# Normalized cross-attention, layer norm and a four-expert routed feed-forward layer

A Trainium2 kernel in raw Bass, and a series of changes to it. Each change is traced through the code, then its result is given.

The kernel handles 2,048 tokens as 16 units of 128 rows, each unit holding two heads, and runs attention with normalized queries and keys in a software pipeline over all five engines. Queries, keys and expert weights are split into a rounded part and a remainder, and the tensor engine sums their products in PSUM. After the residual and a second normalization, router logits decide which tokens each of four experts gathers, transforms with weights streamed in eight chunks, and scatters back. Attention buffers and expert buffers are allocated in two successive scopes, so they share the same SBUF bytes. Counting semaphores, most of them waited on with the unit or chunk number, order the engines and the DMAs.

## The inputs

The reference program's inputs, by name, type and shape:

~~~text
x: float32 [4, 512, 512]
ctx_2048: float32 [4, 512, 512]
L0_ffn_Wg: float32 [512, 4]
L0_ffn_bg: float32 [4]
L0_ffn_W1: float32 [4, 512, 2048]
L0_ffn_W2: float32 [4, 2048, 512]
~~~

## The kernel

This version passes the check below. Parts that the changes do not touch are left out, as marked.

~~~python
from contextlib import ExitStack
import concourse.bass as bass
from concourse import mybir
F32 = mybir.dt.float32
F32R = mybir.dt.float32r
BF16 = mybir.dt.bfloat16
U32 = mybir.dt.uint32
ALU = mybir.AluOpType
ACT = mybir.ActivationFunctionType
AX_X = mybir.AxisListType.X
P = 128
B, S, D = 4, 512, 512
HEADS = 8
DH = S // HEADS
ALPHA = 5.0
NORM_EPS2 = 1e-24
LN_EPS = 1e-5
N_TOK = B * S
UNITS = N_TOK // P
TT = D // P
E, H = 4, 2048
CAP = N_TOK // E
ST = CAP // P
KD = D // P
MT = H // P
CHUNK_M = 2
CHUNKS = MT // CHUNK_M
RAW_BUFS, SPLIT_BUFS = 2, 4
AHEAD = 2
XT_AT = 8
CW = CHUNK_M * P
HALF = KD * CW
KEY_LO, KEY_RANGE, WAYS, ROUNDS = -32.0, 64.0, 32, 6
KEY_MAX, KEY_MIN, KEY_BEND, KEY_SQUEEZE = 16.64, -87.3, 15.0, 8.0
KEY_OUT = -128.0
NO_SLOT = 4096.0
SIGNS = 2 * CAP
QUARTERS = 4
PAY = 5
NO_TOKEN = 2.0 * N_TOK
EARLY = UNITS - 2
C_IDENT, C_BEFORE, C_ONES, C_BLOCK, C_IOTA = (P * n for n in range(5))
C_KVEC = 5 * P
C_PICK = C_KVEC + 1
C_TOK = C_PICK + E
C_TIE = C_TOK + 2 * UNITS
C_OFFD = C_TIE + E * E
C_RESET = C_OFFD + E * E
C_ALL = C_RESET + E * 2 * UNITS
# ... lines 50 to 66 left out
    return c
def xattn_moe_kernel(nc, x, ctx_in, Wg, bg, W1, W2, consts, out):
    x_rows = x.rearrange("b s d -> (b s) d")
    c_rows = ctx_in.rearrange("b s d -> (b s) d")
    out_rows = out.rearrange("b s d -> (b s) d")
    x2n_dram = nc.dram_tensor("x2n_dram", (N_TOK, D), F32, kind="Internal").ap()
    with ExitStack() as stack:
        def sem(name):
            return stack.enter_context(nc.semaphore(name))
        def keep(name, shape, dt=F32):
            return stack.enter_context(nc.sbuf_tensor(name, shape, dt))
        cst = keep("cst", [P, C_ALL])
        wg = keep("wg", [P, KD, E])
        bgb = keep("bgb", [P, E])
        raw = [keep(f"raw{n}", [P, 2 * HALF]) for n in range(RAW_BUFS)]
        w_hi = [keep(f"w_hi{n}", [P, 2 * HALF], F32R) for n in range(SPLIT_BUFS)]
        w_lo = [keep(f"w_lo{n}", [P, 2 * HALF], F32R) for n in range(SPLIT_BUFS)]
        logits = keep("logits", [P, UNITS, E])
        cmp_a = keep("cmp_a", [P, UNITS, E, E])
        cmp_b = keep("cmp_b", [P, UNITS, E, E])
        rank = keep("rank", [P, UNITS, E])
        al = keep("al", [P, UNITS, E])
        margin = keep("margin", [P, UNITS, E])
        p_exp = keep("p_exp", [P, UNITS, E])
        p_sel = keep("p_sel", [P, UNITS, E])
        key = keep("key", [P, UNITS, E])
        key_b = keep("key_b", [P, UNITS, E])
        other = keep("other", [P, UNITS, E])
        clamped = keep("clamped", [P, UNITS, E])
        squeezed = keep("squeezed", [P, UNITS, E])
        bent = keep("bent", [P, UNITS, E])
        key_w = keep("key_w", [P, UNITS, E, WAYS])
# ... lines 99 to 130 left out
        idx_all = keep("idx_all", [P, E, ST], U32)
        prob_all = keep("prob_all", [P, E, ST])
        credit = keep("credit", [P, 1])
        ident = cst[:, C_IDENT:C_IDENT + P]
        with ExitStack() as phase:
            def att(name, shape, dt=F32):
                return phase.enter_context(nc.sbuf_tensor(name, shape, dt))
            x_all = att("x_all", [P, UNITS, D])
            c_sb = [att(f"c_sb{n}", [P, D]) for n in range(2)]
            c_sq = att("c_sq", [P, D])
            x_norm = att("x_norm", [P, D])
            x_sq = att("x_sq", [P, D])
            k_hl = [[att(f"k_hl{h}{n}", [P, D], F32R) for n in range(2)] for h in range(2)]
            q_f = att("q_f", [P, D])
            q_hh = [[att(f"q_hh{h}{n}", [P, D], F32R) for n in range(2)] for h in range(2)]
            q_lo = [att(f"q_lo{n}", [P, D], F32R) for n in range(2)]
            v_t = [att(f"v_t{n}", [P, TT, 4, DH]) for n in range(2)]
            prob = [[att(f"prob{h}{n}", [P, D]) for n in range(2)] for h in range(2)]
            o_sb = att("o_sb", [P, D])
            p_sum = att("p_sum", [P, D])
            p_inv = att("p_inv", [P, D])
            o_norm = att("o_norm", [P, D])
            x2n = [att(f"x2n{n}", [P, D]) for n in range(2)]
            x2n_t = att("x2n_t", [P, KD, P])
            stats = att("stats", [P, 6])
            mv = att("mv", [P, 2])
            var_e = att("var_e", [P, 1])
            rstd = att("rstd", [P, 1])
            pad = att("pad", [P, 1])
            pad2 = att("pad2", [P, 1])
            stats2 = att("stats2", [P, 6])
# ... lines 162 to 165 left out
            ss_max = att("ss_max", [P, 16])
            rnorm = [att(f"rnorm{n}", [P, 2, TT, 2]) for n in range(2)]
            wide_q = att("wide_q", [P, TT, 2, DH])
            power = att("power", [P, 16])
        with ExitStack() as phase:
            def ffn(name, shape, dt=F32):
                return phase.enter_context(nc.sbuf_tensor(name, shape, dt))
            xt_hi = ffn("xt_hi", [P, 2, KD, CAP], F32R)
            xt_lo = ffn("xt_lo", [P, 2, KD, CAP], F32R)
            x_got = ffn("x_got", [P, ST, D])
            o_got = ffn("o_got", [P, ST, D])
            h_f = [ffn(f"h_f{n}", [P, CAP]) for n in range(2)]
            h_hi = [ffn(f"h_hi{n}", [P, CAP], F32R) for n in range(2)]
            h_lo = [ffn(f"h_lo{n}", [P, CAP], F32R) for n in range(2)]
            onehot = [ffn(f"onehot{n}", [P, UNITS, P], BF16) for n in range(2)]
        four = stack.enter_context(nc.psum_tensor("four", [P, 4, 512], F32))
        two = [stack.enter_context(nc.psum_tensor(f"two{n}", [P, 512], F32)) for n in range(2)]
        bank_t = stack.enter_context(nc.psum_tensor("bank_t", [P, 512], F32))
        bank_m = stack.enter_context(nc.psum_tensor("bank_m", [P, 512], F32))
        s_ps, o_ps = four, two
        four_flat = four[:, :, :].rearrange("p a t -> p (a t)")
        acc_ps, z_ps = four, two
        ident_in = sem("ident_in")
        cst_in = sem("cst_in")
        wg_in = sem("wg_in")
        bg_in = sem("bg_in")
        bf_done = sem("bf_done")
        x_in = [sem(f"x_in{n}") for n in range(2)]
        c_in = [sem(f"c_in{n}") for n in range(2)]
        v_ones = sem("v_ones")
        power_set = sem("power_set")
        bn_done = sem("bn_done")
        mv_done = sem("mv_done")
        var_done = sem("var_done")
        rstd_done = sem("rstd_done")
        khi_done = sem("khi_done")
        k_half = sem("k_half")
        k_split = sem("k_split")
        xn_done = sem("xn_done")
        csq_done = sem("csq_done")
        xsq_done = sem("xsq_done")
        xt_done = sem("xt_done")
        ssq_done = sem("ssq_done")
        ssk_done = sem("ssk_done")
        ssq_floor = sem("ssq_floor")
        ssk_floor = sem("ssk_floor")
# ... lines 212 to 275 left out
        def number(u):
            return 2 * u[0] + u[1]
        def after(u):
            return (u[0], 1) if u[1] == 0 else (u[0] + 1, 0)
        def before(u):
            return (u[0], 0) if u[1] == 1 else (u[0] - 1, 1)
        def run_units(engine, unit):
            last = UNITS // 2 - 1
            unit((0, 0), 0, 3)
            unit((0, 1), 1, 3)
            unit((1, 0), 2, 3)
            with engine.Fori(1, last - 1) as h:
                unit((h, 1), 3, 3)
                unit((h + 1, 0), 3, 3)
            unit((last - 1, 1), 3, 2)
            unit((last, 0), 3, 1)
            unit((last, 1), 3, 0)
        def run_experts(engine, expert):
            with engine.Fori(0, E - 1) as e:
                expert(e, False)
            expert(E - 1, True)
        def raw_halves(n):
            return (raw[n][:, 0:HALF].rearrange("p (k c) -> p k c", k=KD),
                    raw[n][:, HALF:2 * HALF].rearrange("p (m d) -> p m d", m=CHUNK_M))
        @block.sync
        def _(sp):
            def load_x(u):
                n = number(u)
                sp.dma_start(x_all[:, bass.ds(n, 1), :],
                             x_rows[bass.ds(n * P, P), :].rearrange("p (a d) -> p a d", a=1)
                             ).then_inc(x_in[u[1]], 16)
            def load_c(u):
                sp.dma_start(c_sb[u[1]][:, :], c_rows[bass.ds(number(u) * P, P), :]).then_inc(c_in[u[1]], 16)
            def load_chunk(e, c):
                n = c % RAW_BUFS
                up, down = raw_halves(n)
                sp.dma_start(up, W1[bass.ds(e, 1), :, c * CW:(c + 1) * CW]
                             .rearrange("a (k p) c -> p (a k) c", p=P)).then_inc(raw_in[n], 16)
                sp.dma_start(down, W2[bass.ds(e, 1), c * CW:(c + 1) * CW, :]
                             .rearrange("a (m p) d -> p (a m) d", p=P)).then_inc(raw_in[n], 16)
# ... lines 316 to 323 left out
            def store_unit(u):
                n = number(u)
                sp.wait_ge(x2_done, n + 1)
                sp.dma_start(out_rows[bass.ds(n * P, P), :].rearrange("p (a d) -> p a d", a=1),
                             x_all[:, bass.ds(n, 1), :]).then_inc(x2_stored, 16)
                sp.wait_ge(x2n_done, n + 1)
                sp.dma_start(x2n_dram[bass.ds(n * P, P), :], x2n[u[1]][:, :]).then_inc(x2n_stored[u[1]], 16)
            def load_next(u):
                n = number(u)
                sp.wait_ge(xn_done, n - 1)
                load_x(u)
                sp.wait_ge(k_split, n - 1)
                sp.wait_ge(v_ready, n - 1)
                load_c(u)
# ... lines 338 to 352 left out
            def expert(e, last):
                for c in range(CHUNKS):
                    k = c + RAW_BUFS
                    if last and k >= CHUNKS:
                        break
                    sp.wait_ge(wlo_done, e * CHUNKS + c + 1)
                    load_chunk(e if k < CHUNKS else e + 1, k % CHUNKS)
            run_experts(sp, expert)
            sp.wait_ge(x2_stored, 16 * UNITS)
            for n in range(2):
                sp.wait_ge(x2n_stored[n], 16 * UNITS // 2)
            sp.wait_ge(scattered, 16 * ST * E)
        @block.gpsimd
        def _(pool):
            def inv_sqrt(dst, src, n):
                return nc.gpsimd.tensor_tensor(dst, src, power[:, 0:n], ALU.pow)
            nc.gpsimd.memset(power[:, :], -0.5).then_inc(power_set, 1)
            for n in range(2):
                nc.gpsimd.memset(v_t[n][:, :, 1:3, :], 1.0).then_inc(v_ones, 1)
            pool.wait_ge(power_set, 1)
            def prepare(u):
                pool.wait_ge(var_done, number(u) + 1)
                inv_sqrt(rstd[:, :], var_e[:, :], 1).then_inc(rstd_done, 1)
            def query_norms(u):
                pool.wait_ge(ssq_floor, number(u) + 1)
                inv_sqrt(rnorm[u[1]][:, 1, :, :].rearrange("p t h -> p (t h)"), ss_max[:, 8:16], 8
                         ).then_inc(rq_done, 1)
            def key_norms(u):
                pool.wait_ge(ssk_floor, number(u) + 1)
                inv_sqrt(rnorm[u[1]][:, 0, :, :].rearrange("p t h -> p (t h)"), ss_max[:, 0:8], 8
                         ).then_inc(rk_done, 1)
            def key_remainders(u, prepared):
                n = number(u)
                pool.wait_ge(khi_done, n + 1)
                if prepared:
# ... lines 388 to 390 left out
                for h in range(2):
                    if h == 1:
                        pool.wait_ge(k_half, n + 1)
                    ch = slice(DH * h, DH * (h + 1))
                    nc.gpsimd.tensor_tensor(k_hl[h][u[1]][DH * (1 - h):DH * (2 - h), :], c_sb[u[1]][ch, :],
                                            k_hl[h][u[1]][ch, :].bitcast(F32), ALU.subtract
                                            ).then_inc(k_split if h else k_half, 1)
                pool.wait_ge(k_split, n + 1)
            def finish(u):
                n = number(u)
                pool.wait_ge(var2_done, n + 1)
                inv_sqrt(rstd2[:, :], var2_e[:, :], 1).then_inc(rstd2_done, 1)
            prepare((0, 0))
            prepare((0, 1))
            query_norms((0, 0))
            key_remainders((0, 0), False)
            key_norms((0, 0))
            query_norms((0, 1))
# ... lines 409 to 422 left out
            def first_low(c):
                pool.wait_ge(whi_done, c + 1)
                nc.gpsimd.tensor_tensor(w_lo[c][:, :], raw[c][:, :], w_hi[c][:, :].bitcast(F32), ALU.subtract
                                        ).then_inc(wlo_done, 1)
            finish((UNITS // 2 - 1, 1))
            for c in range(AHEAD):
                first_low(c)
            pool.wait_ge(logit_done, UNITS)
            pool.wait_ge(x2_stored, 16 * UNITS)
            for n in range(2):
                pool.wait_ge(x2n_stored[n], 16 * UNITS // 2)
            nc.gpsimd.memset(x_got[:, :, :], 0.0).then_inc(got_clear, 1)
            nc.gpsimd.memset(o_got[:, :, :], 0.0).then_inc(got_clear, 1)
            pool.wait_ge(got_clear, 2)
            def gather_x(e):
                pool.wait_ge(idx_done, e + 1)
                for t in range(ST):
                    nc.gpsimd.indirect_dma_start(
                        x_got[:, t, :], None, x2n_dram,
                        bass.IndirectOffsetOnAxis(idx_all[:, e, t:t + 1], 0),
                        bounds_check=N_TOK - 1, oob_is_err=False).then_inc(x_gathered[t], 16)
            gather_x(0)
            for e in range(E):
# ... lines 446 to 450 left out
                for t in range(ST):
                    nc.gpsimd.indirect_dma_start(
                        o_got[:, t, :], None, out_rows,
                        bass.IndirectOffsetOnAxis(idx_all[:, e, t:t + 1], 0),
                        bounds_check=N_TOK - 1, oob_is_err=False).then_inc(o_gathered, 16)
                for t in range(ST):
                    pool.wait_ge(y_done, ST * (e + 1) + t + 1)
                    nc.gpsimd.indirect_dma_start(
                        out_rows, bass.IndirectOffsetOnAxis(idx_all[:, e, t:t + 1], 0), o_got[:, t, :], None,
                        bounds_check=N_TOK - 1, oob_is_err=False).then_inc(scattered, 16)
        @block.scalar
        def _(act):
            def square_queries(u, reused):
                n = number(u)
                act.wait_ge(xt_done, n + 1)
                if reused:
                    act.wait_ge(ssq_done, n)
                nc.scalar.activation(x_sq[:, :], bank_m[:, :], ACT.Square).then_inc(xsq_done, 1)
            def take_v(u, behind):
                n = number(u)
                act.wait_ge(v_ready, n + 1)
                if behind > 1:
                    act.wait_ge(pv_done, TT * (n - 1))
                nc.scalar.activation(v_t[u[1]][:, :, 0:4:3, :],
                                     bank_t[:, :].rearrange("p (t h d) -> p t h d", t=TT, h=2),
                                     ACT.Copy).then_inc(v_taken, 1)
                if behind:
                    act.wait_ge(ssk_done, n)
                nc.scalar.activation(c_sq[:, :], bank_t[:, :], ACT.Square).then_inc(csq_done, 1)
            def round_keys(u, reused):
                n = number(u)
                act.wait_ge(c_in[u[1]], 16 * (u[0] + 1))
                if reused:
                    act.wait_ge(scores_ready, TT * (n - 1))
                for h in range(2):
                    ch = slice(DH * h, DH * (h + 1))
                    last = nc.scalar.activation(k_hl[h][u[1]][ch, :], c_sb[u[1]][ch, :], ACT.Copy)
                last.then_inc(khi_done, 1)
            def repeat_queries(u):
                act.wait_ge(q_done, number(u) + 1)
                for h in range(2):
                    last = nc.scalar.activation(q_hh[h][u[1]][DH * (1 - h):DH * (2 - h), :],
                                                q_f[DH * h:DH * (h + 1), :], ACT.Copy)
                last.then_inc(q_twice, 1)
            def exponentials(u, t, reused):
                g = TT * number(u) + t
                act.wait_ge(scores_ready, g + 1)
                if reused:
                    act.wait_ge(pv_done, g - 1)
                for h in range(2):
                    last = nc.scalar.activation(prob[h][t % 2][:, :], s_ps[:, 2 * (t % 2) + h, :], ACT.Exp,
                                                scale=rnorm[u[1]][:, 0, t, h:h + 1])
                last.then_inc(exp_done, 1)
            def take_o(u, reused):
                n = number(u)
                act.wait_ge(pv_done, TT * (n + 1))
                if reused:
                    act.wait_ge(on_done, n)
                nc.scalar.activation(p_sum[0:DH, :], o_ps[0][DH:P, :], ACT.Copy)
                nc.scalar.activation(o_sb[0:DH, :], o_ps[0][0:DH, :], ACT.Copy).then_inc(o_taken[0], 1)
                nc.scalar.activation(p_sum[DH:P, :], o_ps[1][0:DH, :], ACT.Copy).then_inc(sum_taken, 1)
                nc.scalar.activation(o_sb[DH:P, :], o_ps[1][DH:P, :], ACT.Copy).then_inc(o_taken[1], 1)
            def take_x2t(u):
                act.wait_ge(x2t_ready, number(u) + 1)
                nc.scalar.activation(x2n_t[:, :, :], bank_t[:, :].rearrange("p (k t) -> p k t", k=KD),
                                     ACT.Copy).then_inc(x2t_taken, 1)
# ... lines 517 to 520 left out
            repeat_queries((0, 0))
            square_queries((0, 1), True)
            act.wait_ge(rk_done, 1)
            exponentials((0, 0), 0, False)
            def unit(u, behind, ahead):
                if ahead:
# ... lines 527 to 530 left out
                if behind > 1:
                    take_x2t(before(before(u)))
                exponentials(u, 2, True)
                if ahead:
                    repeat_queries(after(u))
                exponentials(u, 3, True)
                if ahead > 1:
                    square_queries(after(after(u)), True)
                if ahead:
                    act.wait_ge(rk_done, number(u) + 2)
                    exponentials(after(u), 0, True)
                take_o(u, behind > 0)
            run_units(act, unit)
            take_x2t((UNITS // 2 - 1, 0))
            def split_hi(e, c):
                act.wait_ge(raw_in[c % RAW_BUFS], 32 * ((CHUNKS // RAW_BUFS) * e + c // RAW_BUFS + 1))
                nc.scalar.activation(w_hi[c % SPLIT_BUFS][:, :], raw[c % RAW_BUFS][:, :], ACT.Copy
                                     ).then_inc(whi_done, 1)
            act.wait_ge(key_set, 1)
            nc.scalar.activation(key_w[:, 0:EARLY, :, :], key[:, 0:EARLY, :].unsqueeze(3)
                                 .broadcast_to([P, EARLY, E, WAYS]), ACT.Copy).then_inc(key_done, 1)
            for c in range(AHEAD):
                split_hi(0, c)
            def count_signs(r):
                act.wait_ge(thr_done, r + 1)
                nc.scalar.activation(junk_a[:, :], four_flat[:, 0:SIGNS], ACT.Sign, scale=-1.0, bias=thr[:, 0:1],
                                     accum_out=excess[:, :]).then_inc(signs_done, 1)
# ... lines 558 to 569 left out
            def expert(e, last):
                for m in range(MT):
# ... lines 572 to 575 left out
                    if m % CHUNK_M == 0:
                        c = m // CHUNK_M + AHEAD
                        if c < CHUNKS:
                            split_hi(e, c)
# ... lines 580 to 583 left out
        def _(dve):
            def statistics(u):
                n = number(u)
                dve.wait_ge(x_in[u[1]], 16 * (u[0] + 1))
                nc.vector.bn_stats(stats[:, :], x_all[:, bass.ds(n, 1), :].rearrange("p a d -> p (a d)")
                                   ).then_inc(bn_done, 1)
                dve.wait_ge(bn_done, n + 1)
                nc.vector.memset(pad[:, :], 0.0)
                nc.vector.bn_aggr(mv[:, :], stats[:, :]).then_inc(mv_done, 1)
                dve.wait_ge(mv_done, n + 1)
                nc.vector.tensor_scalar(var_e[:, :], mv[:, 1:2], LN_EPS, None, ALU.add).then_inc(var_done, 1)
            def normalize(u):
                n = number(u)
                dve.wait_ge(rstd_done, n + 1)
                nc.vector.tensor_scalar(x_norm[:, :], x_all[:, bass.ds(n, 1), :].rearrange("p a d -> p (a d)"),
                                        mv[:, 0:1], rstd[:, 0:1], ALU.subtract, ALU.mult).then_inc(xn_done, 1)
            def sum_query_squares(u):
                n = number(u)
                dve.wait_ge(xsq_done, n + 1)
                nc.vector.tensor_reduce(ss[:, 8:16], x_sq[:, :].rearrange("p (g d) -> p g d", d=DH), AX_X,
                                        ALU.add).then_inc(ssq_done, 1)
                dve.wait_ge(ssq_done, n + 1)
                nc.vector.tensor_scalar(ss_max[:, 8:16], ss[:, 8:16], NORM_EPS2, None, ALU.max
                                        ).then_inc(ssq_floor, 1)
            def sum_key_squares(u):
                n = number(u)
                dve.wait_ge(csq_done, n + 1)
                nc.vector.tensor_reduce(ss[:, 0:8], c_sq[:, :].rearrange("p (g d) -> p g d", d=DH), AX_X,
                                        ALU.add).then_inc(ssk_done, 1)
                dve.wait_ge(ssk_done, n + 1)
                nc.vector.tensor_scalar(ss_max[:, 0:8], ss[:, 0:8], NORM_EPS2, None, ALU.max
                                        ).then_inc(ssk_floor, 1)
            def take_logits(u):
                n = number(u)
                dve.wait_ge(logit_ready, n + 1)
                nc.vector.tensor_tensor(logits[:, bass.ds(n, 1), :].rearrange("p a e -> p (a e)"),
                                        bank_t[:, 0:E], bgb[:, :], ALU.add).then_inc(logit_done, 1)
            def queries(u, follow, reused):
                n = number(u)
                dve.wait_ge(rq_ready, n + 1)
                if reused:
                    dve.wait_ge(q_twice, n)
                nc.vector.scalar_tensor_tensor(q_f[:, :], x_norm[:, :], ALPHA, bank_m[:, :], ALU.mult, ALU.mult
                                               ).then_inc(q_done, 1)
                dve.wait_ge(q_done, n + 1)
                for h in range(2):
                    ch = slice(DH * h, DH * (h + 1))
                    last = nc.vector.tensor_copy(q_hh[h][u[1]][ch, :], q_f[ch, :])
                last.then_inc(qhi_done, 1)
                if follow is not None:
                    normalize(follow)
                dve.wait_ge(qhi_done, n + 1)
                for h in range(2):
                    ch = slice(DH * h, DH * (h + 1))
                    last = nc.vector.tensor_tensor(q_lo[u[1]][ch, :], q_f[ch, :],
                                                   q_hh[h][u[1]][ch, :].bitcast(F32), ALU.subtract)
                last.then_inc(q_split, 1)
            def widen_queries(u):
                dve.wait_ge(rq_done, number(u) + 1)
                nc.vector.tensor_copy(wide_q[:, :, :, :], rnorm[u[1]][:, 1, :, :].unsqueeze(3)
                                      .broadcast_to([P, TT, 2, DH])).then_inc(wq_done, 1)
            def invert_sums(u):
                n = number(u)
                dve.wait_ge(sum_taken, n + 1)
                nc.vector.reciprocal(p_inv[:, :], p_sum[:, :]).then_inc(inv_done, 1)
            def residual(u):
                n = number(u)
                xu = x_all[:, bass.ds(n, 1), :].rearrange("p a d -> p (a d)")
                dve.wait_ge(o_taken[1], n + 1)
                dve.wait_ge(inv_done, n + 1)
                nc.vector.tensor_tensor(o_norm[:, :], o_sb[:, :], p_inv[:, :], ALU.mult).then_inc(on_done, 1)
                dve.wait_ge(on_done, n + 1)
                nc.vector.tensor_tensor(xu, xu, o_norm[:, :], ALU.add).then_inc(x2_done, 1)
# ... lines 657 to 660 left out
                nc.vector.memset(pad[:, :], 0.0)
                nc.vector.bn_stats(stats2[:, :], xu).then_inc(bn2_done, 1)
                dve.wait_ge(bn2_done, n + 1)
                nc.vector.memset(pad2[:, :], 0.0)
                nc.vector.bn_aggr(mv2[:, :], stats2[:, :]).then_inc(mv2_done, 1)
                dve.wait_ge(mv2_done, n + 1)
                nc.vector.tensor_scalar(var2_e[:, :], mv2[:, 1:2], LN_EPS, None, ALU.add).then_inc(var2_done, 1)
            def normalize_x2(u, reused):
                n = number(u)
                xu = x_all[:, bass.ds(n, 1), :].rearrange("p a d -> p (a d)")
                dve.wait_ge(rstd2_done, n + 1)
                if reused:
                    dve.wait_ge(x2n_stored[u[1]], 16 * u[0])
                nc.vector.tensor_scalar(x2n[u[1]][:, :], xu, mv2[:, 0:1], rstd2[:, 0:1], ALU.subtract, ALU.mult
                                        ).then_inc(x2n_done, 1)
            statistics((0, 0))
            normalize((0, 0))
            statistics((0, 1))
            sum_query_squares((0, 0))
            widen_queries((0, 0))
            sum_key_squares((0, 0))
            queries((0, 0), None, False)
            normalize((0, 1))
            dve.wait_ge(cst_in, 16)
            dve.wait_ge(bg_in, 16)
            nc.vector.tensor_copy(before_b[:, :], cst[:, C_BEFORE:C_BEFORE + P]).then_inc(bf_done, 1)
            nc.vector.tensor_copy(ones_b[:, :], cst[:, C_ONES:C_ONES + P]).then_inc(bf_done, 1)
            nc.vector.tensor_copy(block_b[:, :], cst[:, C_BLOCK:C_BLOCK + P]).then_inc(bf_done, 1)
            for n in range(2):
                nc.vector.tensor_copy(parts[:, :, :, n], cst[:, C_TOK + n * UNITS:C_TOK + (n + 1) * UNITS]
                                      .unsqueeze(1).broadcast_to([P, E, UNITS])).then_inc(bf_done, 1)
# ... lines 692 to 694 left out
            def unit(u, behind, ahead):
                if behind:
                    invert_sums(before(u))
                if ahead:
                    sum_key_squares(after(u))
                    queries(after(u), after(after(u)) if ahead > 1 else None, True)
                if behind:
                    residual(before(u))
# ... lines 703 to 716 left out
            def put(ins):
                done[0] += 1
                ins.then_inc(step, 1)
            def link(ins):
                put(ins)
                dve.wait_ge(step, done[0])
# ... lines 723 to 757 left out
            statistics_x2(end)
            normalize_x2(end, True)
            early = EARLY * P
            dve.wait_ge(key_t, 1)
# ... lines 762 to 772 left out
            def part(n):
                return parts[:, :, :, n].rearrange("p e t -> p t e")
# ... lines 775 to 856 left out
            def one_hot(e, a, b):
                shape = [P, b - a, P]
                nc.vector.tensor_tensor(onehot[e % 2][:, a:b, :],
                                        cst[:, C_IOTA:C_IOTA + P].unsqueeze(1).broadcast_to(shape),
                                        s_lo[:, e, a:b].unsqueeze(2).broadcast_to(shape), ALU.is_equal
                                        ).then_inc(oh_done, 1)
            def payload(e):
                shape = [P, UNITS, ST]
                link(nc.vector.tensor_tensor(sel[:, e, :, :], s_hi[:, e, :].unsqueeze(2).broadcast_to(shape),
                                             cst[:, C_IOTA:C_IOTA + ST].unsqueeze(1).broadcast_to(shape),
                                             ALU.is_equal))
                nc.vector.tensor_tensor(pay[:, e, :, :, :], sel[:, e, :, :].unsqueeze(3).broadcast_to(shape + [PAY]),
                                        parts[:, e, :, :].unsqueeze(2).broadcast_to(shape + [PAY]), ALU.mult
                                        ).then_inc(pay_done, 1)
            def slots_of(e):
                got = four[:, e, 0:ST * PAY].rearrange("p (s c) -> p s c", c=PAY)
                dve.wait_ge(found_ready, e + 1)
                link(nc.vector.tensor_reduce(row[:, e, :], got[:, :, 0:2], AX_X, ALU.add))
                nc.vector.tensor_scalar(idx_all[:, e, :], row[:, e, :], NO_TOKEN, None, ALU.add).then_inc(idx_done, 1)
                nc.vector.tensor_reduce(prob_all[:, e, :], got[:, :, 2:PAY], AX_X, ALU.add).then_inc(prob_done, 1)
# ... lines 877 to 886 left out
            def split_lo(e, c):
                n = CHUNKS * e + c
                dve.wait_ge(whi_done, n + 1)
                nc.vector.tensor_tensor(w_lo[c % SPLIT_BUFS][:, :], raw[c % RAW_BUFS][:, :],
                                        w_hi[c % SPLIT_BUFS][:, :].bitcast(F32), ALU.subtract
                                        ).then_inc(wlo_done, 1)
            def split_tokens(e, t, parity):
                g = ST * e + t
                bank = (bank_t, bank_m)[t % 2][:, :].rearrange("p (a k t) -> p a k t", a=1, k=KD)
                hi = xt_hi[:, bass.ds(parity, 1), :, t * P:(t + 1) * P]
                lo = xt_lo[:, bass.ds(parity, 1), :, t * P:(t + 1) * P]
                dve.wait_ge(xt_ready, g + 1)
                nc.vector.tensor_copy(hi, bank).then_inc(xthi_done, 1)
                dve.wait_ge(xthi_done, g + 1)
                nc.vector.tensor_tensor(lo, bank, hi.bitcast(F32), ALU.subtract).then_inc(xt_split, 1)
            for t in range(ST):
                dve.wait_ge(xthi_done, t + 1)
# ... lines 904 to 912 left out
            def expert(e, last):
                for m in range(MT):
# ... lines 915 to 917 left out
                    if m % CHUNK_M == 0:
                        c = m // CHUNK_M + AHEAD
                        if c < CHUNKS:
                            split_lo(e, c)
# ... lines 922 to 930 left out
            run_experts(dve, expert)
        @block.tensor
        def _(pe):
            def transpose_queries(u):
                pe.wait_ge(xn_done, number(u) + 1)
                for t in range(TT):
                    last = nc.tensor.transpose(bank_m[:, t * P:(t + 1) * P], x_norm[:, t * P:(t + 1) * P], ident)
                last.then_inc(xt_done, 1)
            def values(u):
                pe.wait_ge(c_in[u[1]], 16 * (u[0] + 1))
                for t in range(TT):
                    last = nc.tensor.transpose(bank_t[:, t * P:(t + 1) * P], c_sb[u[1]][:, t * P:(t + 1) * P],
                                               ident)
                last.then_inc(v_ready, 1)
            def spread_queries(u):
                pe.wait_ge(wq_done, number(u) + 1)
                for t in range(TT):
                    last = nc.tensor.transpose(bank_m[:, t * P:(t + 1) * P],
                                               wide_q[:, t, :, :].rearrange("p h d -> p (h d)"), ident)
                last.then_inc(rq_ready, 1)
            def scores(u, t, reused):
                if reused:
                    pe.wait_ge(exp_done, TT * number(u) + t - 1)
                for h in range(2):
                    ch = slice(DH * h, DH * (h + 1))
                    keys = slice(t * P, (t + 1) * P)
                    bank = s_ps[:, 2 * (t % 2) + h, :]
                    nc.tensor.matmul(bank, k_hl[h][u[1]][:, keys], q_hh[h][u[1]][:, :], start=True, stop=False)
                    last = nc.tensor.matmul(bank, k_hl[h][u[1]][ch, keys], q_lo[u[1]][ch, :], start=False, stop=True)
                last.then_inc(scores_ready, 1)
            def weighted_values(u, t, reused=False):
                pe.wait_ge(exp_done, TT * number(u) + t + 1)
                for h in range(2):
                    if reused:
                        pe.wait_ge(o_taken[h], number(u))
                    last = nc.tensor.matmul(o_ps[h][:, :], v_t[u[1]][:, t, 2 * h:2 * h + 2, :]
                                            .rearrange("p a d -> p (a d)"), prob[h][t % 2][:, :],
                                            start=(t == 0), stop=(t == TT - 1))
                last.then_inc(pv_done, 1)
            def transpose_x2(u):
                pe.wait_ge(x2n_done, number(u) + 1)
                for k in range(KD):
                    last = nc.tensor.transpose(bank_t[:, k * P:(k + 1) * P], x2n[u[1]][:, k * P:(k + 1) * P],
                                               ident)
                last.then_inc(x2t_ready, 1)
            def router_logits(u):
                pe.wait_ge(x2t_taken, number(u) + 1)
                for k in range(KD):
                    last = nc.tensor.matmul(bank_t[:, 0:E], x2n_t[:, k, :], wg[:, k, :],
                                            start=(k == 0), stop=(k == KD - 1))
                last.then_inc(logit_ready, 1)
            pe.wait_ge(ident_in, 16)
            transpose_queries((0, 0))
            values((0, 0))
            spread_queries((0, 0))
            pe.wait_ge(q_done, 1)
            transpose_queries((0, 1))
            pe.wait_ge(q_split, 1)
            pe.wait_ge(q_twice, 1)
            pe.wait_ge(k_split, 1)
            scores((0, 0), 0, False)
            def unit(u, behind, ahead):
                n = number(u)
                if behind == 2:
                    pe.wait_ge(wg_in, 16)
                    pe.wait_ge(bf_done, 5)
                scores(u, 1, behind > 0)
                if ahead:
# ... lines 999 to 1005 left out
                weighted_values(u, 0, behind > 0)
                scores(u, 2, True)
                if behind > 1:
                    if ahead:
# ... lines 1010 to 1013 left out
                weighted_values(u, 1)
                scores(u, 3, True)
                if behind > 1:
                    router_logits(before(before(u)))
# ... lines 1018 to 1021 left out
                if ahead:
                    pe.wait_ge(q_split, n + 2)
                    pe.wait_ge(q_twice, n + 2)
                    pe.wait_ge(k_split, n + 2)
                    scores(after(u), 0, True)
                weighted_values(u, 3)
            run_units(pe, unit)
            end = (UNITS // 2 - 1, 1)
            def transpose_keys(a, b, part):
                pe.wait_ge(key_done, part)
                for t in range(a, b):
                    last = nc.tensor.transpose(four[:, t // 4, (t % 4) * P:(t % 4 + 1) * P],
                                               key_w[:, t, :, :].rearrange("p e w -> p (e w)"), ident)
                last.then_inc(key_t, 1)
# ... lines 1036 to 1044 left out
            for r in range(ROUNDS):
                pe.wait_ge(enough_done, r + 1)
                nc.tensor.matmul(bank_m[:, 0:1], block_b[:, :], enough[:, :], start=True, stop=True
                                 ).then_inc(n_ready, 1)
            pe.wait_ge(pick_done, 2)
            nc.tensor.matmul(bank_t[:, 0:2 * E], cst[:, C_ONES:C_ONES + P],
                             lowpick[:, :, :].rearrange("p n e -> p (n e)"), start=True, stop=True
                             ).then_inc(t_ready, 1)
            pe.wait_ge(mask_done, 1)
            flat = E * 2 * UNITS
            mask_flat = mask[:, :, :, :].rearrange("p e g t -> p (e g t)")
            nc.tensor.matmul(two[0][:, flat:2 * flat], ones_b[:, :], mask_flat, start=True, stop=True)
            nc.tensor.matmul(two[0][:, 0:flat], before_b[:, :], mask_flat, start=True, stop=True
                             ).then_inc(pre_ready, 1)
            def find(e):
                pe.wait_ge(pay_done, e + 1)
                for t in range(UNITS):
                    if e == 0 and t % (UNITS // QUARTERS) == 0:
                        pe.wait_ge(oh_done, t // (UNITS // QUARTERS) + 1)
                    elif t == 0:
                        pe.wait_ge(oh_done, QUARTERS + e)
                    last = nc.tensor.matmul(four[:, e, 0:ST * PAY], onehot[e % 2][:, t, :],
                                            pay[:, e, t, :, :].rearrange("p s c -> p (s c)"),
                                            start=(t == 0), stop=(t == UNITS - 1))
                last.then_inc(found_ready, 1)
            def transpose_tokens(t, bank):
                for k in range(KD):
                    last = nc.tensor.transpose(bank[:, k * P:(k + 1) * P], x_got[:, t, k * P:(k + 1) * P], ident)
                last.then_inc(xt_ready, 1)
            def up(e, m, parity, first=False):
                pe.wait_ge(wlo_done, CHUNKS * e + m // CHUNK_M + 1)
                c, z = (m // CHUNK_M) % SPLIT_BUFS, z_ps[m % 2]
                def term(w_part, x_part, k, start=False, stop=False):
                    w = slice(k * CW + (m % CHUNK_M) * P, k * CW + (m % CHUNK_M + 1) * P)
                    x_k = x_part[:, bass.ds(parity, 1), k, :].rearrange("p a t -> p (a t)")
                    return nc.tensor.matmul(z[:, :], w_part[c][:, w], x_k, start=start, stop=stop)
                if first:
                    for k in range(KD):
                        term(w_hi, xt_hi, k, start=(k == 0))
                        term(w_lo, xt_hi, k)
                    pe.wait_ge(xt_split, ST)
                    for k in range(KD):
                        last = term(w_hi, xt_lo, k, stop=(k == KD - 1))
                else:
                    for k in range(KD):
                        term(w_hi, xt_hi, k, start=(k == 0))
                        term(w_hi, xt_lo, k)
                        last = term(w_lo, xt_hi, k, stop=(k == KD - 1))
                last.then_inc(z_ready, 1)
            def down(e, m):
                c = (m // CHUNK_M) % SPLIT_BUFS
                w = slice(HALF + (m % CHUNK_M) * D, HALF + (m % CHUNK_M + 1) * D)
                pe.wait_ge(h_split, MT * e + m + 1)
                for t in range(ST):
                    if m == 0:
                        pe.wait_ge(y_done, ST * e + t + 1)
                    h = slice(t * P, (t + 1) * P)
                    nc.tensor.matmul(acc_ps[:, t, :], h_hi[m % 2][:, h], w_hi[c][:, w],
                                     start=(m == 0), stop=False)
# ... lines 1104 to 1131 left out
_INS = ["x", "ctx_2048", "L0_ffn_Wg", "L0_ffn_bg", "L0_ffn_W1", "L0_ffn_W2"]
def kernel(**inputs):
# ... lines 1134 to 1138 left out
    for name, a in [(n, np.ascontiguousarray(inputs[n])) for n in _INS] + [("consts", constants())]:
        arrays[f"in_{name}"] = a
        args.append(nc.dram_tensor(f"in_{name}", a.shape, F32, kind="ExternalInput").ap())
    out = nc.dram_tensor("out_0", (B, S, D), F32, kind="ExternalOutput").ap()
# ... lines 1143 to 1146 left out
~~~

## The check

Each version is built for the chip and then run in the instruction-level simulator with its race detector on. The run must end, and the outputs must be finite and agree with the reference within bounds. A version can fail by a data race (a PSUM bank conflict among them), a semaphore race, a deadlock, NaN or inf, wrong values, a read of memory that it has not written, or a refusal by the build. The simulator fills memory that was never written with NaN and refuses most reads of bytes that still belong to an earlier tile.

## Change 1, to the kernel above

~~~diff
--- before.py
+++ after.py
@@ -79,8 +79,8 @@
         wg = keep("wg", [P, KD, E])
         bgb = keep("bgb", [P, E])
         raw = [keep(f"raw{n}", [P, 2 * HALF]) for n in range(RAW_BUFS)]
-        w_hi = [keep(f"w_hi{n}", [P, 2 * HALF], F32R) for n in range(SPLIT_BUFS)]
-        w_lo = [keep(f"w_lo{n}", [P, 2 * HALF], F32R) for n in range(SPLIT_BUFS)]
+        w_hi = [keep(f"w_hi{n}", [P, 2 * HALF], F32R) for n in range(AHEAD)]
+        w_lo = [keep(f"w_lo{n}", [P, 2 * HALF], F32R) for n in range(AHEAD)]
         logits = keep("logits", [P, UNITS, E])
         cmp_a = keep("cmp_a", [P, UNITS, E, E])
         cmp_b = keep("cmp_b", [P, UNITS, E, E])
@@ -143,7 +143,7 @@
             k_hl = [[att(f"k_hl{h}{n}", [P, D], F32R) for n in range(2)] for h in range(2)]
             q_f = att("q_f", [P, D])
             q_hh = [[att(f"q_hh{h}{n}", [P, D], F32R) for n in range(2)] for h in range(2)]
-            q_lo = [att(f"q_lo{n}", [P, D], F32R) for n in range(2)]
+            q_lo = [[att(f"q_lo{h}{n}", [P, D], F32R) for n in range(2)] for h in range(2)]
             v_t = [att(f"v_t{n}", [P, TT, 4, DH]) for n in range(2)]
             prob = [[att(f"prob{h}{n}", [P, D]) for n in range(2)] for h in range(2)]
             o_sb = att("o_sb", [P, D])
@@ -178,6 +178,8 @@
             h_hi = [ffn(f"h_hi{n}", [P, CAP], F32R) for n in range(2)]
             h_lo = [ffn(f"h_lo{n}", [P, CAP], F32R) for n in range(2)]
             onehot = [ffn(f"onehot{n}", [P, UNITS, P], BF16) for n in range(2)]
+            w_hi += [ffn(f"w_hi{n}", [P, 2 * HALF], F32R) for n in range(AHEAD, SPLIT_BUFS)]
+            w_lo += [ffn(f"w_lo{n}", [P, 2 * HALF], F32R) for n in range(AHEAD, SPLIT_BUFS)]
         four = stack.enter_context(nc.psum_tensor("four", [P, 4, 512], F32))
         two = [stack.enter_context(nc.psum_tensor(f"two{n}", [P, 512], F32)) for n in range(2)]
         bank_t = stack.enter_context(nc.psum_tensor("bank_t", [P, 512], F32))
@@ -193,6 +195,7 @@
         x_in = [sem(f"x_in{n}") for n in range(2)]
         c_in = [sem(f"c_in{n}") for n in range(2)]
         v_ones = sem("v_ones")
+        q_blank = sem("q_blank")
         power_set = sem("power_set")
         bn_done = sem("bn_done")
         mv_done = sem("mv_done")
@@ -635,7 +638,7 @@
                 dve.wait_ge(qhi_done, n + 1)
                 for h in range(2):
                     ch = slice(DH * h, DH * (h + 1))
-                    last = nc.vector.tensor_tensor(q_lo[u[1]][ch, :], q_f[ch, :],
+                    last = nc.vector.tensor_tensor(q_lo[h][u[1]][ch, :], q_f[ch, :],
                                                    q_hh[h][u[1]][ch, :].bitcast(F32), ALU.subtract)
                 last.then_inc(q_split, 1)
             def widen_queries(u):
@@ -673,6 +676,9 @@
                     dve.wait_ge(x2n_stored[u[1]], 16 * u[0])
                 nc.vector.tensor_scalar(x2n[u[1]][:, :], xu, mv2[:, 0:1], rstd2[:, 0:1], ALU.subtract, ALU.mult
                                         ).then_inc(x2n_done, 1)
+            for n in range(2):
+                for h in range(2):
+                    nc.vector.memset(q_lo[h][n][DH * (1 - h):DH * (2 - h), :].bitcast(F32), 0.0).then_inc(q_blank, 1)
             statistics((0, 0))
             normalize((0, 0))
             statistics((0, 1))
@@ -952,11 +958,10 @@
                 if reused:
                     pe.wait_ge(exp_done, TT * number(u) + t - 1)
                 for h in range(2):
-                    ch = slice(DH * h, DH * (h + 1))
                     keys = slice(t * P, (t + 1) * P)
                     bank = s_ps[:, 2 * (t % 2) + h, :]
                     nc.tensor.matmul(bank, k_hl[h][u[1]][:, keys], q_hh[h][u[1]][:, :], start=True, stop=False)
-                    last = nc.tensor.matmul(bank, k_hl[h][u[1]][ch, keys], q_lo[u[1]][ch, :], start=False, stop=True)
+                    last = nc.tensor.matmul(bank, k_hl[h][u[1]][:, keys], q_lo[h][u[1]][:, :], start=False, stop=True)
                 last.then_inc(scores_ready, 1)
             def weighted_values(u, t, reused=False):
                 pe.wait_ge(exp_done, TT * number(u) + t + 1)
@@ -980,6 +985,7 @@
                                             start=(k == 0), stop=(k == KD - 1))
                 last.then_inc(logit_ready, 1)
             pe.wait_ge(ident_in, 16)
+            pe.wait_ge(q_blank, 4)
             transpose_queries((0, 0))
             values((0, 0))
             spread_queries((0, 0))
~~~

The change gives `q_lo` a full-height buffer per half with its other rows zeroed once, contracts all rows in `scores`, and moves two `w_hi` and two `w_lo` buffers into the expert phase's memory. Two things are to be checked: whether every access to attention buffers sharing bytes with the moved buffers finishes before their first writes, and whether `q_blank` orders the zeroed `q_lo` rows before `scores` reads them.

Before the moved tensors the expert scope holds 69,632 bytes per partition, and the attention scope holds as many through the four `q_lo`. The moved `w_hi` pair therefore lies on `v_t` and `prob`, and the moved `w_lo` pair on `o_sb` through `x2n_t`, the statistics and part of `wide_q`. The scalar engine reaches `split_hi(0, 2)` only after `take_o` of the last unit waited for `pv_done` at 64, the last matmul reading `v_t` and `prob`. The vector engine reaches `split_lo(0, 2)` behind `dve.wait_ge(xthi_done, t + 1)`. Those tokens are gathered after Pool waits for `logit_done` at 16 and each `x2n_stored` at 128. `logit_done` at 16 follows the last unit's attention, residual, transposes and router matmuls, so no reader remains.

Four vector memsets each raise `q_blank` by one, and `pe.wait_ge(q_blank, 4)` needs all four before the first transpose, hence before any `scores`. `queries` writes only rows `ch`, disjoint from the zeroed rows and covered by `q_split`. The zero rows add nothing to the contraction.

Verdict: it passes the check.

Result: the version passed the check.

## Change 2, on top of change 1

~~~diff
--- before.py
+++ after.py
@@ -372,6 +372,9 @@
             nc.gpsimd.memset(power[:, :], -0.5).then_inc(power_set, 1)
             for n in range(2):
                 nc.gpsimd.memset(v_t[n][:, :, 1:3, :], 1.0).then_inc(v_ones, 1)
+            for n in range(2):
+                for h in range(2):
+                    nc.gpsimd.memset(q_lo[h][n][DH * (1 - h):DH * (2 - h), :].bitcast(F32), 0.0).then_inc(q_blank, 1)
             pool.wait_ge(power_set, 1)
             def prepare(u):
                 pool.wait_ge(var_done, number(u) + 1)
~~~

The change adds four GPSIMD memsets that zero the same `q_lo` rows the vector engine already zeroes, each also incrementing `q_blank`. Two things are to be checked: whether the two engines' writes to the same `q_lo` rows are ordered against each other, and whether `pe.wait_ge(q_blank, 4)` still implies that every write to those rows has landed before `scores` reads them.

The vector memsets open that engine's program, and the added Pool memsets follow those of `v_t`. Neither group waits on a semaphore that the other raises, so their writes to each 64-row block are unordered, a fault in itself. `q_blank` now collects eight increments, and `pe.wait_ge(q_blank, 4)` can pass on the vector engine's four alone, with Pool writes still outstanding.

An earlier fault lies inside Pool's own queue. The memset of `v_t[1]` covers 128 partitions, so Q7 core 4 writes partitions 64 to 79. The next instruction zeroes `q_lo[0][0]` from row `DH * (1 - h)` = 64; its shares of sixteen are dealt from its first row, so core 0 writes partitions 64 to 79. The Trainium skill's "GPSIMD Engine Reference" says that consecutive Pool instructions are no barrier between cores. No wait separates the two, as `pool.wait_ge(power_set, 1)` stands after the loop. Two cores can write the same partitions at once, which can corrupt data or hang Pool. This holds as the first added memset issues, before it writes any byte shared with the vector engine.

Verdict: it fails with a data race.

Result: the version failed with a data race.

~~~text
RaceCondition: Serialization hazard (Pool instruction with Q7 core 4 writing SBUF partitions 64-79 then Pool instruction with Q7 core 0 writing SBUF partitions 64-79): the earlier instruction is Pool instruction #7 and engine Pool is only synchronized with Pool instructions through #4 when the current instruction issues; two Q7 cores both reading, or both writing, the same 16 SBUF partitions at the same time can corrupt data and hang the Pool engine (seen on trn2 hardware). Make the Pool engine wait for the earlier instruction's completion before it issues the current one.
Earlier instruction:
I-344 :  PL Memset out=[dt.float32@v_t1_set+64:[[1024, 128], [256, 4], [1, 128]]] mode=Const constant=1065353216  update:S[v_ones]++1
Current instruction:
[cut]
~~~

## Change 3, on top of change 1

~~~diff
--- before.py
+++ after.py
@@ -985,7 +985,6 @@
                                             start=(k == 0), stop=(k == KD - 1))
                 last.then_inc(logit_ready, 1)
             pe.wait_ge(ident_in, 16)
-            pe.wait_ge(q_blank, 4)
             transpose_queries((0, 0))
             values((0, 0))
             spread_queries((0, 0))
~~~

The change removes the tensor engine's wait on `q_blank`, leaving the four vector memsets of `q_lo` and their increments in place. Two things are to be checked: whether the `q_split` waits ahead of each unit's first `scores` also order that unit's `q_lo` memsets before the matmul that reads them, and whether every `q_lo` row that `scores` reads is written by a memset or by `queries`.

The vector engine's four `q_lo` memsets stand ahead of `statistics((0, 0))`, and `queries((0, 0), None, False)` comes later in the same program. `queries` waits for `q_done` and `qhi_done`, both raised by vector instructions behind the memsets, and its last subtraction then raises `q_split`. The Trainium skill's "PSUM — Partial Sum Buffer" gives VectorE a strict FIFO queue and lets an engine-attached increment fire on completion. `q_split` at 1 therefore follows all four memsets, for both values of `n`. The tensor engine executes `pe.wait_ge(q_split, 1)` before `scores((0, 0), 0, False)` and `pe.wait_ge(q_split, n + 2)` before `scores(after(u), 0, True)`. The transposes issued earlier read `x_norm`, `c_sb` and `wide_q`, never `q_lo`.

`scores` reads 128 rows of `q_lo[h][u[1]]`. For `h` = 0 the memset writes rows 64 to 127 and `queries` rows 0 to 63; for `h` = 1 the halves swap. Later units rewrite only rows `ch`, so the zeros last through all 16 units. `q_blank` still rises to 4, and no printed wait needs it.

Verdict: it passes the check.

Result: the version passed the check.
